# Initial credits on producer/consumer semaphores in both phases, with the matching wait values

A Trainium2 kernel in raw Bass, reviewed for correctness before it was run.

## The reference

~~~python
import numpy as np
import jax
import jax.numpy as jnp
def _softmax(x, axis=-1):
    return jax.nn.softmax(x, axis=axis)
def _gelu(x):
    return jax.nn.gelu(x, approximate=True)
def _silu(x):
    return jax.nn.silu(x)
def _sigmoid(x):
    return jax.nn.sigmoid(x)
def _layernorm(x, axis=-1, eps=1e-5):
    m = jnp.mean(x, axis=axis, keepdims=True)
    v = jnp.var(x, axis=axis, keepdims=True)
    return (x - m) / jnp.sqrt(v + eps)
def _scatter_add(tgt, idx, src, axis=0):
    return tgt.at[idx].add(src)
def _segment_sum(src, seg, n):
    return jax.ops.segment_sum(src, seg, n)
kernel_name = 'mk_conv_preact_d2_conv_nchw64_a99eca'
def setup_inputs(seed: int = 0):
    np.random.seed(seed)
    _w = jnp.asarray
    def _rec_inputs():
        import jax
        import jax.numpy as jnp
        _gk = jax.random.key(seed)
        x = 7.22e-05 + 1 * jax.random.normal(jax.random.fold_in(_gk, 1), (8, 64, 128, 128), jnp.float32)
        return x
    x = _rec_inputs()
    def _L0_conv_setup():
        import jax, jax.numpy as jnp
        import numpy as np
        ATT = 16
        SK = 3
        LK = 13
        LEVELS = 4
        B, C, H, W = (8, 64, 128, 128)
        OUT = 64
        def _conv(x, w, b=None, pad=0, dil=1):
            y = jax.lax.conv_general_dilated(x, w, (1, 1), [(pad, pad), (pad, pad)], rhs_dilation=(dil, dil), dimension_numbers=('NCHW', 'OIHW', 'NCHW'))
            return y if b is None else y + b[None, :, None, None]
        def _conv1x1(x, w, b):
            return jnp.einsum('oc,bchw->bohw', w, x) + b[None, :, None, None]
        def _conv_att2(x, kg_w1, kg_b1, kg_w2, kg_b2, lk_filter, fus_w, fus_b):
            b = x.shape[0]
            f_att, f_idt = (x[:, :ATT], x[:, ATT:])
            pooled = f_att.mean(axis=(2, 3))
            hdn = jax.nn.gelu(pooled @ kg_w1.T + kg_b1, approximate=False)
            ker = (hdn @ kg_w2.T + kg_b2).reshape(b, ATT, 1, SK, SK)
            def dyn(xi, ki):
                return jax.lax.conv_general_dilated(xi[None], ki, (1, 1), [(SK // 2, SK // 2)] * 2, dimension_numbers=('NCHW', 'OIHW', 'NCHW'), feature_group_count=ATT)[0]
            out_dk = jax.vmap(dyn)(f_att, ker)
            out_lk = _conv(f_att, lk_filter, pad=LK // 2)
            out = jnp.concatenate([out_lk + out_dk, f_idt], axis=1)
            return _conv1x1(out, fus_w, fus_b)
        def _msdam(x, ds_w3, ds_b3, ds_w1, ds_b1, kg_w1, kg_b1, kg_w2, kg_b2, lk_filter, fus_w, fus_b, fin_w, fin_b):
            att = lambda t: _conv_att2(t, kg_w1, kg_b1, kg_w2, kg_b2, lk_filter, fus_w, fus_b)
            feats = []
            for i in range(LEVELS):
                y = x
                if i > 0:
                    k = 2 ** i
                    bb, cc, hh, ww = y.shape
                    y = y.reshape(bb, cc, hh // k, k, ww // k, k).mean(axis=(3, 5))
                    d = 2 * (i + 1) + 1
                else:
                    d = 1
                y = jax.nn.relu(_conv(y, ds_w3[i], ds_b3[i], pad=d, dil=d))
                y = _conv1x1(y, ds_w1[i], ds_b1[i])
                feats.append(y)
            out = att(feats[0])
            for i in range(1, LEVELS):
                k = 2 ** i
                out = out + jnp.repeat(jnp.repeat(att(feats[i]), k, axis=2), k, axis=3)
            return _conv1x1(out, fin_w, fin_b)
        key = jax.random.key(seed)
        ks = jax.random.split(key, 8)
        def rn(k, shape, fan_in):
            return jax.random.normal(k, shape, jnp.float32) / np.float32(np.sqrt(fan_in))
        return {'x': jax.random.normal(ks[0], (B, C, H, W), jnp.float32), 'ds_w3': rn(ks[1], (LEVELS, C, C, 3, 3), C * 9), 'ds_b3': jnp.zeros((LEVELS, C), jnp.float32), 'ds_w1': rn(ks[2], (LEVELS, C, C), C), 'ds_b1': jnp.zeros((LEVELS, C), jnp.float32), 'kg_w1': rn(ks[3], (ATT // 2, ATT), ATT), 'kg_b1': jnp.zeros((ATT // 2,), jnp.float32), 'kg_w2': rn(ks[4], (ATT * SK * SK, ATT // 2), ATT // 2), 'kg_b2': jnp.zeros((ATT * SK * SK,), jnp.float32), 'lk_filter': rn(ks[5], (ATT, ATT, LK, LK), ATT * LK * LK), 'fus_w': rn(ks[6], (C, C), C), 'fus_b': jnp.zeros((C,), jnp.float32), 'fin_w': rn(ks[7], (OUT, C), C), 'fin_b': jnp.zeros((OUT,), jnp.float32)}
    _L0_conv_all = _L0_conv_setup()
    _L0_conv_in = {k: v for k, v in _L0_conv_all.items() if k in ('ds_w3', 'ds_b3', 'ds_w1', 'ds_b1', 'kg_w1', 'kg_b1', 'kg_w2', 'kg_b2', 'lk_filter', 'fus_w', 'fus_b', 'fin_w', 'fin_b', )}
    del _L0_conv_all
    def _L1_conv_setup():
        import jax, jax.numpy as jnp
        import numpy as np
        from jax import lax
        DN = ('NCHW', 'OIHW', 'NCHW')
        key = jax.random.key(seed)
        ks = jax.random.split(key, 7)
        B, IC, OC, H, W = (8, 64, 64, 128, 128)
        return {'x': jax.random.normal(ks[0], (B, IC, H, W), jnp.float32), 'w3': jax.random.normal(ks[1], (OC, IC, 3, 3), jnp.float32) * 0.05, 'b3': jax.random.normal(ks[2], (OC,), jnp.float32) * 0.05, 'w5': jax.random.normal(ks[3], (OC, IC, 5, 5), jnp.float32) * 0.05, 'b5': jax.random.normal(ks[4], (OC,), jnp.float32) * 0.05, 'wr': jax.random.normal(ks[5], (OC, 10, 1, 1), jnp.float32) * 0.1, 'br': jax.random.normal(ks[6], (OC,), jnp.float32) * 0.05}
    _L1_conv_all = _L1_conv_setup()
    _L1_conv_in = {k: v for k, v in _L1_conv_all.items() if k in ('w3', 'b3', 'w5', 'b5', 'wr', 'br', )}
    del _L1_conv_all
    return {
        "x": x,
        "L0_conv_ds_w3": _L0_conv_in["ds_w3"],
        "L0_conv_ds_b3": _L0_conv_in["ds_b3"],
        "L0_conv_ds_w1": _L0_conv_in["ds_w1"],
        "L0_conv_ds_b1": _L0_conv_in["ds_b1"],
        "L0_conv_kg_w1": _L0_conv_in["kg_w1"],
        "L0_conv_kg_b1": _L0_conv_in["kg_b1"],
        "L0_conv_kg_w2": _L0_conv_in["kg_w2"],
        "L0_conv_kg_b2": _L0_conv_in["kg_b2"],
        "L0_conv_lk_filter": _L0_conv_in["lk_filter"],
        "L0_conv_fus_w": _L0_conv_in["fus_w"],
        "L0_conv_fus_b": _L0_conv_in["fus_b"],
        "L0_conv_fin_w": _L0_conv_in["fin_w"],
        "L0_conv_fin_b": _L0_conv_in["fin_b"],
        "L1_conv_w3": _L1_conv_in["w3"],
        "L1_conv_b3": _L1_conv_in["b3"],
        "L1_conv_w5": _L1_conv_in["w5"],
        "L1_conv_b5": _L1_conv_in["b5"],
        "L1_conv_wr": _L1_conv_in["wr"],
        "L1_conv_br": _L1_conv_in["br"],
    }
def reference(x, L0_conv_ds_w3, L0_conv_ds_b3, L0_conv_ds_w1, L0_conv_ds_b1, L0_conv_kg_w1, L0_conv_kg_b1, L0_conv_kg_w2, L0_conv_kg_b2, L0_conv_lk_filter, L0_conv_fus_w, L0_conv_fus_b, L0_conv_fin_w, L0_conv_fin_b, L1_conv_w3, L1_conv_b3, L1_conv_w5, L1_conv_b5, L1_conv_wr, L1_conv_br):
    import jax
    import jax.numpy as jnp
    def _L0_conv_ref(x, ds_w3, ds_b3, ds_w1, ds_b1, kg_w1, kg_b1, kg_w2, kg_b2, lk_filter, fus_w, fus_b, fin_w, fin_b):
        import jax, jax.numpy as jnp
        import numpy as np
        ATT = 16
        SK = 3
        LK = 13
        LEVELS = 4
        B, C, H, W = (8, 64, 128, 128)
        OUT = 64
        def _conv(x, w, b=None, pad=0, dil=1):
            y = jax.lax.conv_general_dilated(x, w, (1, 1), [(pad, pad), (pad, pad)], rhs_dilation=(dil, dil), dimension_numbers=('NCHW', 'OIHW', 'NCHW'))
            return y if b is None else y + b[None, :, None, None]
        def _conv1x1(x, w, b):
            return jnp.einsum('oc,bchw->bohw', w, x) + b[None, :, None, None]
        def _conv_att2(x, kg_w1, kg_b1, kg_w2, kg_b2, lk_filter, fus_w, fus_b):
            b = x.shape[0]
            f_att, f_idt = (x[:, :ATT], x[:, ATT:])
            pooled = f_att.mean(axis=(2, 3))
            hdn = jax.nn.gelu(pooled @ kg_w1.T + kg_b1, approximate=False)
            ker = (hdn @ kg_w2.T + kg_b2).reshape(b, ATT, 1, SK, SK)
            def dyn(xi, ki):
                return jax.lax.conv_general_dilated(xi[None], ki, (1, 1), [(SK // 2, SK // 2)] * 2, dimension_numbers=('NCHW', 'OIHW', 'NCHW'), feature_group_count=ATT)[0]
            out_dk = jax.vmap(dyn)(f_att, ker)
            out_lk = _conv(f_att, lk_filter, pad=LK // 2)
            out = jnp.concatenate([out_lk + out_dk, f_idt], axis=1)
            return _conv1x1(out, fus_w, fus_b)
        def _msdam(x, ds_w3, ds_b3, ds_w1, ds_b1, kg_w1, kg_b1, kg_w2, kg_b2, lk_filter, fus_w, fus_b, fin_w, fin_b):
            att = lambda t: _conv_att2(t, kg_w1, kg_b1, kg_w2, kg_b2, lk_filter, fus_w, fus_b)
            feats = []
            for i in range(LEVELS):
                y = x
                if i > 0:
                    k = 2 ** i
                    bb, cc, hh, ww = y.shape
                    y = y.reshape(bb, cc, hh // k, k, ww // k, k).mean(axis=(3, 5))
                    d = 2 * (i + 1) + 1
                else:
                    d = 1
                y = jax.nn.relu(_conv(y, ds_w3[i], ds_b3[i], pad=d, dil=d))
                y = _conv1x1(y, ds_w1[i], ds_b1[i])
                feats.append(y)
            out = att(feats[0])
            for i in range(1, LEVELS):
                k = 2 ** i
                out = out + jnp.repeat(jnp.repeat(att(feats[i]), k, axis=2), k, axis=3)
            return _conv1x1(out, fin_w, fin_b)
        return _msdam(x, ds_w3, ds_b3, ds_w1, ds_b1, kg_w1, kg_b1, kg_w2, kg_b2, lk_filter, fus_w, fus_b, fin_w, fin_b)
    def _L1_conv_ref(x, w3, b3, w5, b5, wr, br):
        import jax, jax.numpy as jnp
        import numpy as np
        from jax import lax
        DN = ('NCHW', 'OIHW', 'NCHW')
        y3 = lax.conv_general_dilated(x, w3, (1, 1), 'SAME', dimension_numbers=DN) + b3[None, :, None, None]
        y5 = lax.conv_general_dilated(x, w5, (1, 1), 'SAME', dimension_numbers=DN) + b5[None, :, None, None]
        B, C, H, W = y3.shape
        P = jnp.pad(y3, ((0, 0), (0, 0), (1, 1), (1, 1)))
        shifts = [P[:, :, 2 - sw:2 - sw + H, 2 - sh:2 - sh + W] for sh in range(3) for sw in range(3)]
        stacked = jnp.stack([y5] + shifts, axis=2)
        out = jnp.einsum('bcghw,cg->bchw', stacked, wr[:, :, 0, 0]) + br[None, :, None, None]
        return out
    def _gn(v, G=32, eps=1e-5):
        B_, C_, H_, W_ = v.shape
        g = v.reshape(B_, G, C_ // G, H_, W_)
        m = jnp.mean(g, axis=(2, 3, 4), keepdims=True)
        s = jnp.var(g, axis=(2, 3, 4), keepdims=True)
        return ((g - m) / jnp.sqrt(s + eps)).reshape(v.shape)
    def _ln_c(v, eps=1e-6):
        m = jnp.mean(v, axis=1, keepdims=True)
        s = jnp.var(v, axis=1, keepdims=True)
        return (v - m) / jnp.sqrt(s + eps)
    def _ln_t(v, eps=1e-5):
        m = jnp.mean(v, axis=-1, keepdims=True)
        s = jnp.var(v, axis=-1, keepdims=True)
        return (v - m) / jnp.sqrt(s + eps)
    def _to_tokens(v):
        B_, C_, H_, W_ = v.shape
        return v.reshape(B_, C_, H_ * W_).transpose(0, 2, 1)
    def _from_tokens(t, like):
        B_, C_, H_, W_ = like.shape
        return t.transpose(0, 2, 1).reshape(B_, C_, H_, W_)
    x = x + _L0_conv_ref(_gn(x), L0_conv_ds_w3, L0_conv_ds_b3, L0_conv_ds_w1, L0_conv_ds_b1, L0_conv_kg_w1, L0_conv_kg_b1, L0_conv_kg_w2, L0_conv_kg_b2, L0_conv_lk_filter, L0_conv_fus_w, L0_conv_fus_b, L0_conv_fin_w, L0_conv_fin_b)
    x = x + _L1_conv_ref(_gn(x), L1_conv_w3, L1_conv_b3, L1_conv_w5, L1_conv_b5, L1_conv_wr, L1_conv_br)
    return x
_drawn_inputs = setup_inputs
def setup_inputs(seed=0):
    import zlib
    import numpy as np
    out = dict(_drawn_inputs(seed))
    spreads = {'L0_conv_ds_b3': (0.0, 0.1),
     'L0_conv_ds_b1': (0.0, 0.1),
     'L0_conv_kg_b1': (0.0, 0.1),
     'L0_conv_kg_b2': (0.0, 0.1),
     'L0_conv_fus_b': (0.0, 0.1),
     'L0_conv_fin_b': (0.0, 0.1)}
    factors = {'L1_conv_b3': 5.014, 'L1_conv_b5': 8.0}
    for name, (base, spread) in spreads.items():
        noise = np.random.default_rng([zlib.crc32(name.encode()), seed]).standard_normal(out[name].shape)
        drawn = base * np.exp(spread * noise) if base else spread * noise
        out[name] = jnp.asarray(drawn.astype(out[name].dtype))
    for name, factor in factors.items():
        out[name] = (out[name] * factor).astype(out[name].dtype)
    return out
~~~

## The kernel before

This version passed the check below.

Parts that the change does not touch are left out, as marked.

~~~python
from contextlib import ExitStack
import numpy as np
import concourse.bass as bass
from concourse import mybir
F32 = mybir.dt.float32
F32R = mybir.dt.float32r
ALU = mybir.AluOpType
ACT = mybir.ActivationFunctionType
AX = mybir.AxisListType
P = 128
B, C, H, W = 8, 64, 128, 128
ATT = 16
NI = C - ATT
LK = 13
LEVELS = 4
EPS = 1e-5
NPAIR = H // 2
NPB, NCB = 7, 4
DYN = [(pb, cb) for pb in (2, 3, 4) for cb in (1, 2)]
ND = len(DYN)
NSTAT = NPB * NCB - ND
SIDE = {1: 64, 2: 32, 3: 16}
DIL = {1: 5, 2: 7, 3: 9}
def slot(dr, dc):
    return (dc // 2) * 4 + dr * 2 + dc % 2
PIX = [(dr, dc) for dr in range(2) for dc in range(4)]
# ... lines 27 to 39 left out
def conv_kernel(nc, x, w3t, w1t, w1, b3, b1, kgw1t, kgb1, kgw2, kgb2, lkt, fus, fusb, fint, finb,
                c3t, c5t, c3b, c5b, wr, wrt, br, tapmask, chmask, slotmask, groupavg, out):
    zs = nc.dram_tensor("z_pooled", (B, C, NPAIR, W // 2), F32)
    with ExitStack() as ctx:
        def sb(name, shape, dt=F32, stack=ctx):
            return stack.enter_context(nc.sbuf_tensor(name, shape, dt))
        def sem(name, stack=ctx):
            return stack.enter_context(nc.semaphore(name))
        def psum(name, shape):
            return ctx.enter_context(nc.psum_tensor(name, shape, F32))
# ... lines 50 to 80 left out
        def alone(eng):
            eng.sem_inc(passed, 1)
        with ExitStack() as st:
            s_ld = sem("s_ld", st)
# ... lines 85 to 115 left out
            NLD = len(loads)
# ... lines 117 to 214 left out
        DSTEPS = 6
# ... lines 216 to 229 left out
        GSTEPS = 6
# ... lines 231 to 273 left out
        with ExitStack() as st:
# ... lines 275 to 302 left out
            NCH = len(chunks)
            MAIN = NCH + 3
            QF = 6
            Q = QF + 24
# ... lines 307 to 382 left out
            qful = s1("qful")
            qfree = s1("qfree")
            r_h = s1("r_h")
            r_l = s1("r_l")
            f_h = s1("f_h")
            f_z = s1("f_z")
# ... lines 389 to 394 left out
            l_h = s1("l_h")
            l_l = s1("l_l")
            zst = s1("zst")
            def nview(a, lv):
                d, n, m = DIL[lv], prow[lv], plen[lv]
                return a[lv][:, d:d + n * m].rearrange("p (r c) -> p r c", c=m)[:, :, 0:SIDE[lv]]
            def edge_fills(lv):
                d, n2, rows = DIL[lv], half[lv], prow[lv]
                fills = [(0, 0, d), (1, n2 + d, rows)]
                if d > n2:
                    fills += [(0, d + 2 * n2, rows), (1, 0, d - n2)]
                return fills
            NFILL = sum(len(edge_fills(lv)) for lv in SIDE)
            assert NFILL == 8
            with nc.Block() as block:
                @block.sync
                def _(sp):
                    sp.sem_inc(bn_done, 2)
                    sp.sem_inc(pl_done, 2)
                    sp.sem_inc(mfree, 2)
                    sp.sem_inc(qfree, 2)
                    sp.sem_inc(r_l, 2)
                    def prep(i):
                        with sp.Fori(0, 8) as t:
                            for h in range(2):
                                sp.wait_ge(bn_done, 16 * i + 2 * t + h + 1)
                                sp.wait_ge(pl_done, 16 * i + 2 * t + h + 1)
                                for r in range(2):
                                    sp.dma_start(xc[r * C:r * C + C, h, :, :],
                                                 x[i, :, bass.ds(t * 8 + (4 * h + r * (H // 2)), 4), :]
                                                 ).then_inc(xc_full[h], 16)
                        sp.wait_ge(p_done, i + 1)
                        for lv in order:
                            d, n2 = DIL[lv], half[lv]
                            k = min(d, n2)
                            sp.dma_start(pl[lv][0:C, d + n2:d + n2 + k, :],
                                         pl[lv][C:P, d:d + k, :]).then_inc(halo, 16)
                            sp.dma_start(pl[lv][C:P, d - k:d, :],
                                         pl[lv][0:C, d + n2 - k:d + n2, :]).then_inc(halo, 16)
                    def store(i):
                        sp.wait_ge(qfree, 2 + Q * (i + 1))
                        alone(sp)
                        for r in range(2):
                            sp.dma_start(zs.ap()[i, :, 32 * r:32 * r + 32, :], z[1][r * C:r * C + C, :, :]).then_inc(zst, 16)
                    prep(0)
                    with sp.Fori(0, B - 1) as i:
                        prep(i + 1)
                        store(i)
                    store(B - 1)
                    sp.wait_ge(zst, 32 * B)
                @block.gpsimd
                def _(pool):
                    def quad_sum(dst, src, k):
                        alone(pool)
                        v = src.rearrange("p (r a) (c b) -> p r a c b", a=2, b=2)
                        pool.tensor_tensor(dst, v[:, :, 0, :, 0], v[:, :, 0, :, 1], ALU.add).then_inc(p_acc, 1)
                        pool.wait_ge(p_acc, k + 1)
                        alone(pool)
                        pool.tensor_tensor(dst, dst, v[:, :, 1, :, 0], ALU.add).then_inc(p_acc, 1)
                        pool.wait_ge(p_acc, k + 2)
                        alone(pool)
                        return pool.tensor_tensor(dst, dst, v[:, :, 1, :, 1], ALU.add)
                    def prep(i):
                        with pool.Fori(0, 8) as t:
                            for h in range(2):
                                pool.wait_ge(xc_full[h], 32 * (8 * i + t + 1))
                                quad_sum(pl[1][:, bass.ds(t * 4 + (DIL[1] + 2 * h), 2), :], xc[:, h, :, :],
                                         i * 36 + t * 4 + 2 * h).then_inc(pl_done, 1)
                        pool.wait_ge(pl_done, 2 + 16 * (i + 1))
                        quad_sum(pl[2][:, DIL[2]:DIL[2] + 16, :], pl[1][:, DIL[1]:DIL[1] + 32, :],
                                 i * 36 + 32).then_inc(p_done2, 1)
                        pool.wait_ge(p_done2, i + 1)
                        quad_sum(pl[3][:, DIL[3]:DIL[3] + 8, :], pl[2][:, DIL[2]:DIL[2] + 16, :],
                                 i * 36 + 34).then_inc(p_done, 1)
                    def body(i, last):
# ... lines 470 to 474 left out
                        for k, (lv, r0, nr) in enumerate(chunks):
                            pool.wait_ge(r_h, NCH * i + k + 1)
                            s = SIDE[lv]
                            pool.tensor_tensor(rl[lv][:, r0:r0 + nr, 2:2 + s],
                                               rf[:, k % 2, 0:nr * s].rearrange("p (r c) -> p r c", c=s),
                                               rh[lv][:, r0:r0 + nr, 2:2 + s].bitcast(F32),
                                               ALU.subtract).then_inc(r_l, 1)
                        pool.wait_ge(qfree, 2 + Q * i + QF)
                        alone(pool)
                        for lv in order:
# ... lines 485 to 497 left out
                def _(act):
                    def body(i, last):
# ... lines 500 to 502 left out
                        for k, (lv, r0, nr) in enumerate(chunks):
                            act.wait_ge(main, MAIN * i + k + 1)
                            act.wait_ge(r_l, NCH * i + k + 1)
                            n = nr * SIDE[lv]
                            act.activation(rf[:, k % 2, 0:n], ps_main[:, k % 2, 0:n], ACT.Relu,
# ... lines 508 to 516 left out
                        for k, lv in enumerate(order):
                            act.wait_ge(main, MAIN * i + NCH + k + 1)
                            act.wait_ge(qfree, 2 + Q * i + QF + 8 * k)
                            n = SIDE[lv] * SIDE[lv] // 8
                            act.activation(lh[:, 0:n], ps_main[:, (NCH + k) % 2, 0:n], ACT.Identity).then_inc(l_h, 1)
# ... lines 522 to 528 left out
                def _(dve):
# ... lines 530 to 553 left out
                    def y_out(i, k):
                        lv = order[k]
                        for p, (dr, dc) in enumerate(PIX):
# ... lines 557 to 561 left out
                            if lv == 3:
                                dve.tensor_copy(dst, src).then_inc(qfree, 1)
                            else:
                                dve.tensor_tensor(dst, src, z[lv + 1][:, :, dc // 2::2], ALU.add).then_inc(qfree, 1)
                    def split_lk(i, k):
                        n = SIDE[order[k]] ** 2 // 8
# ... lines 568 to 574 left out
                    def body(i, last):
# ... lines 576 to 589 left out
                        for k, (lv, hf) in enumerate(fuses):
                            dve.wait_ge(f_h, QF * i + k + 1)
                            n, q = half[lv] // 2, SIDE[lv] // 4
                            p0 = 3 + n * hf
                            ps = ps_q[:, k % 2, 0:n * (q + 2)].rearrange("p (n q) -> p n q", q=q + 2)
                            dve.scalar_tensor_tensor(fl[lv][:, p0:p0 + n, 1:q + 2], ps[:, :, 0:q + 1],
                                                     b1a[:, lv:lv + 1], fh[lv][:, p0:p0 + n, 1:q + 2].bitcast(F32),
                                                     ALU.add, ALU.subtract).then_inc(qfree, 1)
                        chain_dve(dve, i, order, pooled_s, chain, ker_s)
                        dve.wait_ge(ker_s, i + 1)
                        dyn.start(i)
                        dyn_tiles(i, 0)
                        split_lk(i, 0)
                        dyn_tiles(i, 1)
                        y_out(i, 0)
                        split_lk(i, 1)
                        dyn_tiles(i, 2)
                        if not last:
                            dve.wait_ge(n_l, 3 * (i + 1))
                            alone(dve)
                            prep(i + 1)
                        dve.wait_ge(qfree, 2 + Q * i + QF + 8)
                        y_out(i, 1)
                        split_lk(i, 2)
                        dve.wait_ge(qfree, 2 + Q * i + QF + 16)
                        dve.wait_ge(zst, 32 * i)
                        y_out(i, 2)
                    prep(0)
                    with dve.Fori(0, B - 1) as i:
                        body(i, False)
                    body(B - 1, True)
                @block.tensor
                def _(pe):
                    def y_part(i, k):
                        lv = order[k]
                        pe.wait_ge(mfree, 2 + MAIN * i + NCH + k + 1)
                        n, q = half[lv] // 2, SIDE[lv] // 4
                        for p, (dr, dc) in enumerate(PIX):
                            u = QF + 8 * k + p
                            pe.wait_ge(qfree, Q * i + u + 1)
                            o = ps_q[:, u % 2, 0:n * q].rearrange("p (n q) -> p n q", q=q)
                            v = (slice(None), slice(dr, None, 2), slice(2 + dc, 2 + dc + 4 * q - 3, 4))
                            product(pe, o, idt_h[:, lv, :], idt_l[:, lv, :], rh[lv][v], rl[lv][v], True, False)
                            for hf in range(2):
                                g = slice(slot(dr, dc) * P + C * (1 - hf), slot(dr, dc) * P + C * (1 - hf) + P)
                                m = slice(hf * n * q, (hf + 1) * n * q)
                                mm = product(pe, ps_q[:, u % 2, 0:n * q], ga_h[:, g], ga_l[:, g], lh[:, m], ll[:, m],
                                             False, hf == 1)
                            mm.then_inc(qful, 1)
                    def body(i, last):
                        for k, (lv, r0, nr) in enumerate(chunks):
# ... lines 641 to 649 left out
                            mm.then_inc(main, 1)
                        pe.wait_ge(r_l, 2 + NCH * (i + 1))
                        chain_pooled(pe, i, order, sums, chain)
                        for k, lv in enumerate(order):
                            pe.wait_ge(qfree, Q * i + 2 * k + 2)
                            n, q = half[lv] // 2, SIDE[lv] // 4 + 2
                            for j, (dr, dc) in enumerate(PIX):
# ... lines 657 to 683 left out
        NW = NPAIR // 4
        with ExitStack() as st:
# ... lines 686 to 839 left out
            mrow = sb("mrow", [P, W], stack=st)
            rs = sb("rs0", [P, NW], stack=st)
            MAIN, Q = 36, 48
            QY = 2 * NW
            MB, MC = NW, NW + 4
            assert MAIN == MC + NW and Q == QY + 16
            m_cp, e_in = s2("m_cp"), s2("e_in")
            m_row = s2("m_row")
            xw_full = [s2("xw_full0"), s2("xw_full1")]
            res_full = [s2("res_full0"), s2("res_full1")]
            x_n, x_h, x_l = s2("x_n"), s2("x_h"), s2("x_l")
            main, mfree, qful, qfree = s2("main"), s2("mfree"), s2("qful"), s2("qfree")
            r_h, r_l, x_z, f_h, f_z = s2("r_h"), s2("r_l"), s2("x_z"), s2("f_h"), s2("f_z")
            sums = Steps(s2("sums"), 1)
            pooled_s, chain, hdn_s, ker_s = s2("pooled"), s2("chain"), s2("hdn"), s2("ker")
# ... lines 855 to 857 left out
            avg, root = s2("avg"), s2("root")
            y_n, y_h, y_l = s2("y_n"), s2("y_h"), s2("y_l")
            e_mm, e_out = s2("e_mm"), s2("e_out")
            o_row, o_done = s2("o_row"), s2("o_done")
            stored = [s2("stored0"), s2("stored1")]
            xp = x.rearrange("b c (p r) w -> b c p r w", r=2)
            op = out.rearrange("b c (p r) w -> b c p r w", r=2)
            def windows(eng, first, body):
                for w in range(first, 2):
                    body(w, w % 2)
                with eng.Fori(1, NW // 2 - 1) as t:
                    for h in range(2):
                        body(2 * t + h, h)
                for w in range(NW - 2, NW):
                    body(w, w % 2)
            def is_last(w, k):
                return isinstance(w, int) and w + k >= NW
            def is_first(w, k):
                return isinstance(w, int) and w < k
            with nc.Block() as block:
                @block.sync
                def _(sp):
                    sp.sem_inc(mfree, 2)
                    sp.sem_inc(qfree, 2)
                    def load(i, w, h):
                        lo, hi = slice(0, C), slice(C, P)
                        sp.wait_ge(x_n, NW * i if is_first(w, 2) else NW * i + w - 1)
                        alone(sp)
                        full = xw_full[h]
                        if is_first(w, 1):
                            sp.wait_ge(m_row, i + 1)
                            alone(sp)
                            sp.dma_start(xw[lo, h, 0, :], mrow[lo, :]).then_inc(full, 16)
                        else:
                            sp.dma_start(xw[lo, h, 0, :], xp[i, :, 4 * w - 1, 1, :]).then_inc(full, 16)
                        sp.dma_start(xw[lo, h, 1:5, :], xp[i, :, bass.ds(4 * w, 4), 1, :]).then_inc(full, 16)
                        if is_last(w, 1):
                            sp.dma_start(xw[hi, h, 0:4, :], xp[i, :, bass.ds(4 * w, 4), 0, :]).then_inc(full, 16)
                            sp.dma_start(xw[hi, h, 4, :], mrow[hi, :]).then_inc(full, 16)
                        else:
                            sp.dma_start(xw[hi, h, 0:4, :], xp[i, :, bass.ds(4 * w, 4), 0, :]).then_inc(full, 16)
                            sp.dma_start(xw[hi, h, 4, :], xp[i, :, 4 * w + 4, 0, :]).then_inc(full, 16)
                        sp.wait_ge(qfree, Q * i if is_first(w, 2) else Q * i + 2 * w)
                        alone(sp)
                        for r in range(2):
                            hp = slice(r * C, r * C + C)
                            sp.dma_start(xres[hp, h, :, :], xp[i, :, bass.ds(4 * w, 4), r, :]).then_inc(res_full[h], 16)
                            sp.dma_start(zw[hp, h, :, :], zs.ap()[i, :, bass.ds(4 * w, 4), :]).then_inc(res_full[h], 16)
                    with sp.Fori(0, B) as i:
                        windows(sp, 0, lambda w, h: load(i, w, h))
                @block.gpsimd
                def _(pool):
                    def x_low(i, w, h):
                        pool.wait_ge(x_h, NW * i + w + 1)
                        pool.tensor_tensor(xl[:, h, :, 1:1 + W], xnf[:, :, :], xh[:, h, :, 1:1 + W].bitcast(F32),
                                           ALU.subtract).then_inc(x_l, 1)
                    def stage_a(i, w, h):
                        pool.wait_ge(res_full[h], 64 * (8 * i + w // 2 + 1))
                        v = xres[:, h, :, :].rearrange("p a (b c) -> p (a b) c", c=2)
                        zz = zw[:, h, :, :].rearrange("p a b -> p (a b)").unsqueeze(2).to_broadcast([P, 256, 2])
                        pool.tensor_tensor(v, v, zz, ALU.add).then_inc(x_z, 1)
                        pool.wait_ge(r_h, NW * i + w + 1)
                        pool.tensor_tensor(rl[:, h, :, 2:2 + W], rf[:, :].rearrange("p (a b) -> p a b", b=W),
                                           rh[:, h, :, 2:2 + W].bitcast(F32), ALU.subtract).then_inc(r_l, 1)
                        if not is_last(w, 2):
                            x_low(i, w + 2, h)
                    def y_low(i, v, h):
                        pool.wait_ge(y_h, NW * i + v + 1)
                        pool.tensor_tensor(yl[:, h, :, 2:2 + W], xn1[:, :, :], yh[:, h, :, 2:2 + W].bitcast(F32),
                                           ALU.subtract).then_inc(y_l, 1)
                    with pool.Fori(0, B) as i:
                        for w in range(2):
                            x_low(i, w, w)
                        windows(pool, 0, lambda w, h: stage_a(i, w, h))
                        pool.wait_ge(qfree, 2 + Q * i + QY)
                        alone(pool)
                        for t in (fh, fl):
                            pool.memset(t[0:C, 3:3 + NPAIR, 1:2].bitcast(F32), 0.0).then_inc(f_z, 1)
                            pool.memset(t[C:P, 3:3 + NPAIR, 33:34].bitcast(F32), 0.0).then_inc(f_z, 1)
                        pool.wait_ge(f_z, 4 * (i + 1))
                        windows(pool, 0, lambda v, h: y_low(i, v, h))
                @block.scalar
                def _(act):
                    def x_high(i, w, h):
                        act.wait_ge(x_n, NW * i + w + 1)
                        if not is_first(w, 2):
                            act.wait_ge(main, MAIN * i + w - 1)
                        act.activation(xh[:, h, :, 1:1 + W], xnf[:, :, :], ACT.Identity).then_inc(x_h, 1)
                    def f_high(i, w, h):
                        act.wait_ge(qful, Q * i + 2 * w + 1)
                        ps = ps_q[:, 0, 0:136].rearrange("p (n q) -> p n q", q=34)
                        act.activation(fh[:, bass.ds(4 * w + 3, 4), 1:34], ps[:, :, 0:33], ACT.Identity,
                                       bias=b1a[:, 0:1]).then_inc(f_h, 1)
                    def stage_a(i, w, h):
                        act.wait_ge(main, MAIN * i + w + 1)
                        act.wait_ge(r_l, NW * i + w)
                        act.activation(rf[:, :], ps_main[:, h, :], ACT.Relu, bias=b3p[:, 0:1],
                                       accum_out=rs[:, bass.ds(w, 1)]).then_inc(mfree, 1)
                        if not is_first(w, 1):
                            f_high(i, w - 1, 1 - h)
                        if not is_last(w, 2):
                            x_high(i, w + 2, h)
                    def y_high(i, v, h):
                        act.wait_ge(y_n, NW * i + v + 1)
                        if not is_first(v, 2):
                            act.wait_ge(main, MAIN * i + MC + v - 1)
                        act.activation(yh[:, h, :, 2:2 + W], xn1[:, :, :], ACT.Identity).then_inc(y_h, 1)
                    def store(i, v, h):
                        act.wait_ge(o_done, NW * i + v + 1)
                        for r in range(2):
                            act.dma_start(op[i, :, bass.ds(4 * v, 4), r, :],
                                          ot[r * C:r * C + C, h, :, :]).then_inc(stored[h], 16)
                    def stage_c(i, v, h):
                        if not is_last(v, 2):
                            y_high(i, v + 2, h)
                        store(i, v, h)
                    with act.Fori(0, B) as i:
                        for w in range(2):
                            x_high(i, w, w)
                        windows(act, 0, lambda w, h: stage_a(i, w, h))
                        f_high(i, NW - 1, 1)
                        chain_act(act, i, 1, chain, hdn_s)
                        for c in range(4):
                            act.wait_ge(main, MAIN * i + MB + c + 1)
                            if c >= 2:
                                act.wait_ge(qful, Q * i + QY + 4 * (c - 1))
                            act.activation(lh[:, c % 2, :], ps_main[:, c % 2, :], ACT.Identity).then_inc(l_h, 1)
                        group_stats_act(act, stats, i, root)
                        for v in range(2):
                            y_high(i, v, v)
                        windows(act, 0, lambda v, h: stage_c(i, v, h))
                    for h in range(2):
                        act.wait_ge(stored[h], 32 * B * NW // 2)
                @block.vector
                def _(dve):
                    def x_norm(i, w, h):
                        dve.wait_ge(xw_full[h], 64 * (8 * i + w // 2 + 1))
                        dve.wait_ge(x_l, NW * i + w)
                        dve.tensor_scalar(xnf[:, :, :], xw[:, h, :, :], m0[:, 0:1], m0[:, 1:2], ALU.subtract,
                                          ALU.mult).then_inc(x_n, 1)
                    def a_out(i, w, h):
                        dve.wait_ge(f_h, NW * i + w + 1)
                        ps = ps_q[:, 0, 0:136].rearrange("p (n q) -> p n q", q=34)
                        dve.scalar_tensor_tensor(fl[:, bass.ds(4 * w + 3, 4), 1:34], ps[:, :, 0:33], b1a[:, 0:1],
                                                 fh[:, bass.ds(4 * w + 3, 4), 1:34].bitcast(F32), ALU.add,
                                                 ALU.subtract).then_inc(qfree, 1)
                        dve.wait_ge(qful, Q * i + 2 * w + 2)
                        dve.wait_ge(x_z, NW * i + w + 1)
                        dve.scalar_tensor_tensor(x1[:, bass.ds(4 * w + 1, 4), :].rearrange("p a b -> p (a b)"),
                                                 ps_q[:, 1, :], bz[:, 0:1],
                                                 xres[:, h, :, :].rearrange("p a b -> p (a b)"), ALU.add,
                                                 ALU.add).then_inc(qfree, 1)
                    def stage_a(i, w, h):
                        dve.wait_ge(mfree, 2 + MAIN * i + w + 1)
                        if not is_first(w, 2):
                            dve.wait_ge(qful, Q * i + 2 * w - 2)
                        dve.tensor_copy(rh[:, h, :, 2:2 + W],
                                        rf[:, :].rearrange("p (a b) -> p a b", b=W)).then_inc(r_h, 1)
                        if not is_first(w, 1):
                            a_out(i, w - 1, 1 - h)
                        if not is_last(w, 2):
                            x_norm(i, w + 2, h)
                    def low_lk(i, c):
                        dve.wait_ge(l_h, 4 * i + c + 1)
                        dve.tensor_tensor(ll[:, c % 2, :], ps_main[:, c % 2, :], lh[:, c % 2, :].bitcast(F32),
                                          ALU.subtract).then_inc(mfree, 1)
                    def add_attention(i, c):
                        for dc in range(4):
                            dve.wait_ge(qful, Q * i + QY + 4 * c + dc + 1)
                            v = x1[:, 1 + 16 * c:17 + 16 * c, dc::4]
                            dve.tensor_tensor(v, v, ps_q[:, dc % 2, :].rearrange("p (n q) -> p n q", q=32),
                                              ALU.add).then_inc(qfree, 1)
                        dve.wait_ge(qfree, 2 + Q * i + QY + 4 * c + 4)
                        for k in range(4):
                            dve.bn_stats(stat[:, 4 * c + k, :],
                                         x1[:, 1 + 16 * c + 4 * k:5 + 16 * c + 4 * k, :].rearrange("p a b -> p (a b)")
                                         ).then_inc(bn, 1)
                    def y_norm(i, v):
                        dve.wait_ge(y_l, NW * i + v)
                        dve.tensor_scalar(xn1[:, :, :], x1[:, bass.ds(4 * v, 6), :], m1[:, 0:1], m1[:, 1:2],
                                          ALU.subtract, ALU.mult).then_inc(y_n, 1)
                    def stage_c(i, v, h):
                        dve.wait_ge(main, MAIN * i + MC + v + 1)
                        dve.wait_ge(stored[h], 32 * (8 * i + v // 2))
                        o = ot[:, h, :, :]
                        dve.scalar_tensor_tensor(o.rearrange("p a b -> p (a b)"), ps_main[:, h, :], out_b[:, 0:1],
                                                 x1[:, bass.ds(4 * v + 1, 4), :].rearrange("p a b -> p (a b)"),
                                                 ALU.add, ALU.add).then_inc(mfree, 1)
                        dve.wait_ge(mfree, 2 + MAIN * i + MC + v + 1)
                        for first, r, pair in ((True, 0, 0), (False, 1, 3)):
                            if (is_first(v, 1) if first else is_last(v, 1)):
                                hp = slice(r * C, r * C + C)
                                dve.tensor_tensor(o[hp, pair, :], o[hp, pair, :], edge[hp, 0:W],
                                                  ALU.subtract).then_inc(o_row, 1)
                                dve.wait_ge(o_row, 2 * i + r + 1)
                        e = edge[:, W:].rearrange("p (s n) -> p n s", s=2)[:, bass.ds(4 * v, 4), :]
                        dve.tensor_tensor(o[:, :, 0:W:W - 1], o[:, :, 0:W:W - 1], e, ALU.subtract).then_inc(o_done, 1)
                        if not is_last(v, 2):
                            y_norm(i, v + 2)
                    with dve.Fori(0, B) as i:
                        dve.tensor_copy(m0[:, :], gn0[:, bass.ds(i, 1), :].rearrange("p a b -> p (a b)")).then_inc(m_cp, 1)
                        dve.wait_ge(m_cp, i + 1)
                        dve.tensor_scalar(mrow[:, :], zeros[:, 0, :], m0[:, 0:1], None, ALU.add).then_inc(m_row, 1)
                        for w in range(2):
                            x_norm(i, w, w)
                        windows(dve, 0, lambda w, h: stage_a(i, w, h))
                        sums.start(i)
                        sums.done(dve.tensor_reduce(rsum[:, 0:1], rs[:, :], AX.X, ALU.add))
                        a_out(i, NW - 1, 1)
                        chain_dve(dve, i, (0,), pooled_s, chain, ker_s)
                        dve.wait_ge(ker_s, i + 1)
                        dyn.start(i)
                        dynamic_tiles(dve, dyn, kerr[:, 0, :])
                        dve.wait_ge(qfree, 2 + Q * i + QY)
                        low_lk(i, 0)
                        low_lk(i, 1)
# ... lines 1074 to 1084 left out
                        stats.done(dve.tensor_scalar(x1[:, 0:NPAIR + 2:NPAIR + 1, :], zeros[:, :, :], m1[:, 0:1],
                                                     None, ALU.add))
                        stats.wait(dve)
                        y_norm(i, 0)
                        y_norm(i, 1)
                        stats.done(dve.tensor_scalar(colf[:, :, :].rearrange("p s n -> p n s"),
                                                     x1[:, :, 0:W:W - 1], m1[:, 0:1], m1[:, 1:2], ALU.subtract, ALU.mult))
                        for r, pair in ((0, 1), (1, NPAIR)):
                            hp = slice(r * C, r * C + C)
                            ins = dve.tensor_scalar(rowf[hp, 2:2 + W], x1[hp, pair, :], m1[hp, 0:1], m1[hp, 1:2],
                                                    ALU.subtract, ALU.mult)
                            if r == 0:
                                ins.then_inc(e_in, 1)
                            else:
                                stats.done(ins)
                        dve.wait_ge(e_mm, i + 1)
                        dve.tensor_tensor(edge[:, :], ps_edge[:, 0:256], edge_b[:, :], ALU.add).then_inc(e_out, 1)
                        dve.wait_ge(e_out, i + 1)
                        windows(dve, 0, lambda v, h: stage_c(i, v, h))
                @block.tensor
                def _(pe):
                    def conv3(i, w, h):
                        pe.wait_ge(x_l, NW * i + w + 1)
                        pe.wait_ge(mfree, MAIN * i + w + 1)
                        o = ps_main[:, h, :].rearrange("p (a b) -> p a b", b=W)
                        for blk in range(2):
                            for kx in range(3):
                                v = (slice(None), h, slice(blk, blk + 4), slice(kx, kx + W))
                                mm = product(pe, o, t3_h[:, blk, kx, :], t3_l[:, blk, kx, :], xh[v], xl[v],
                                             blk + kx == 0, blk + kx == 3)
                        mm.then_inc(main, 1)
                    def pointwise(i, w, h):
                        pe.wait_ge(r_l, NW * i + w + 1)
                        pe.wait_ge(qfree, Q * i + 2 * w + 1)
                        for dc in range(4):
                            v = (slice(None), h, slice(None), slice(dc, dc + 133, 4))
                            mm = product(pe, ps_q[:, 0, 0:136].rearrange("p (n q) -> p n q", q=34), fa_h[:, dc, :],
                                         fa_l[:, dc, :], rh[v], rl[v], dc == 0, dc == 3)
                        mm.then_inc(qful, 1)
                        pe.wait_ge(qfree, Q * i + 2 * w + 2)
                        v = (slice(None), h, slice(None), slice(2, 2 + W))
                        product(pe, ps_q[:, 1, :].rearrange("p (a b) -> p a b", b=W), idt_h[:, 0, :], idt_l[:, 0, :],
                                rh[v], rl[v], True, True).then_inc(qful, 1)
                    def stage_a(i, w, h):
                        conv3(i, w, h)
                        pointwise(i, w - 1, 1 - h)
                    def attention(i, c):
                        pe.wait_ge(mfree, 2 + MAIN * i + MB + c + 1)
                        for dc in range(4):
                            pe.wait_ge(qfree, Q * i + QY + 4 * c + dc + 1)
                            product(pe, ps_q[:, dc % 2, :], ga_h[:, dc, :], ga_l[:, dc, :], lh[:, c % 2, :],
                                    ll[:, c % 2, :], True, True).then_inc(qful, 1)
                    def conv5(i, v, h):
                        pe.wait_ge(y_l, NW * i + v + 1)
                        pe.wait_ge(mfree, MAIN * i + MC + v + 1)
                        o = ps_main[:, h, :].rearrange("p (a b) -> p a b", b=W)
                        for blk in range(3):
                            for kx in range(5):
                                a = (slice(None), h, slice(blk, blk + 4), slice(kx, kx + W))
                                mm = product(pe, o, c5_h[:, blk, kx, :], c5_l[:, blk, kx, :], yh[a], yl[a],
                                             blk + kx == 0, blk + kx == 6)
                        mm.then_inc(main, 1)
                    with pe.Fori(0, B) as i:
                        conv3(i, 0, 0)
                        windows(pe, 1, lambda w, h: stage_a(i, w, h))
                        chain_pooled(pe, i, (0,), sums, chain)
                        pointwise(i, NW - 1, 1)
                        pe.wait_ge(f_z, 4 * (i + 1))
                        for c in range(4):
                            between = {}
                            if c == 0:
                                between = {4: lambda: chain_hidden(pe, i, 1, pooled_s, chain),
                                           9: lambda: chain_taps(pe, i, 1, hdn_s, chain),
                                           NSTAT: lambda: dyn.at(pe, i, DSTEPS)}
                            pe.wait_ge(mfree, MAIN * i + MB + c + 1)
                            large_filter(pe, ps_main[:, c % 2, :].rearrange("p (n q) -> p n q", q=32), fh, fl,
# ... lines 1161 to 1202 left out
def kernel(x, L0_conv_ds_w3, L0_conv_ds_b3, L0_conv_ds_w1, L0_conv_ds_b1, L0_conv_kg_w1, L0_conv_kg_b1,
# ... lines 1204 to 1227 left out
    for name, v in arrays.items():
        v = np.ascontiguousarray(v)
        feeds["in_" + name] = v
        aps[name] = nc.dram_tensor("in_" + name, v.shape, mybir.dt.from_np(v.dtype), kind="ExternalInput").ap()
    out = nc.dram_tensor("out_0", (B, C, H, W), F32, kind="ExternalOutput").ap()
# ... lines 1233 to 1236 left out
~~~

## The change

The kernel's semaphores count steps across all images, and several first-trip waits ask for a count of zero. This version gives those semaphores a starting credit from the sync engine: 1 for `x_n`, `x_l`, `r_l` and `y_l`, and 16 for `zst` and both `stored`. Every wait on them is raised by the same amount, so each first wait has a real increment behind it. The first-window wait on `qfree` in `load` becomes `Q * i + 1`, which the existing credit of 2 covers.

~~~diff
--- before.py
+++ after.py
@@ -413,8 +413,9 @@
                     sp.sem_inc(pl_done, 2)
                     sp.sem_inc(mfree, 2)
                     sp.sem_inc(qfree, 2)
                     sp.sem_inc(r_l, 2)
+                    sp.sem_inc(zst, 16)
                     def prep(i):
                         with sp.Fori(0, 8) as t:
                             for h in range(2):
                                 sp.wait_ge(bn_done, 16 * i + 2 * t + h + 1)
@@ -440,9 +441,9 @@
                     with sp.Fori(0, B - 1) as i:
                         prep(i + 1)
                         store(i)
                     store(B - 1)
-                    sp.wait_ge(zst, 32 * B)
+                    sp.wait_ge(zst, 16 + 32 * B)
                 @block.gpsimd
                 def _(pool):
                     def quad_sum(dst, src, k):
                         alone(pool)
@@ -611,9 +612,9 @@
                         dve.wait_ge(qfree, 2 + Q * i + QF + 8)
                         y_out(i, 1)
                         split_lk(i, 2)
                         dve.wait_ge(qfree, 2 + Q * i + QF + 16)
-                        dve.wait_ge(zst, 32 * i)
+                        dve.wait_ge(zst, 16 + 32 * i)
                         y_out(i, 2)
                     prep(0)
                     with dve.Fori(0, B - 1) as i:
                         body(i, False)
@@ -878,11 +879,15 @@
                 @block.sync
                 def _(sp):
                     sp.sem_inc(mfree, 2)
                     sp.sem_inc(qfree, 2)
+                    for s in (x_n, x_l, r_l, y_l):
+                        sp.sem_inc(s, 1)
+                    for s in stored:
+                        sp.sem_inc(s, 16)
                     def load(i, w, h):
                         lo, hi = slice(0, C), slice(C, P)
-                        sp.wait_ge(x_n, NW * i if is_first(w, 2) else NW * i + w - 1)
+                        sp.wait_ge(x_n, 1 + NW * i if is_first(w, 2) else NW * i + w)
                         alone(sp)
                         full = xw_full[h]
                         if is_first(w, 1):
                             sp.wait_ge(m_row, i + 1)
@@ -896,9 +901,9 @@
                             sp.dma_start(xw[hi, h, 4, :], mrow[hi, :]).then_inc(full, 16)
                         else:
                             sp.dma_start(xw[hi, h, 0:4, :], xp[i, :, bass.ds(4 * w, 4), 0, :]).then_inc(full, 16)
                             sp.dma_start(xw[hi, h, 4, :], xp[i, :, 4 * w + 4, 0, :]).then_inc(full, 16)
-                        sp.wait_ge(qfree, Q * i if is_first(w, 2) else Q * i + 2 * w)
+                        sp.wait_ge(qfree, Q * i + 1 if is_first(w, 2) else Q * i + 2 * w)
                         alone(sp)
                         for r in range(2):
                             hp = slice(r * C, r * C + C)
                             sp.dma_start(xres[hp, h, :, :], xp[i, :, bass.ds(4 * w, 4), r, :]).then_inc(res_full[h], 16)
@@ -938,9 +943,9 @@
                         windows(pool, 0, lambda v, h: y_low(i, v, h))
                 @block.scalar
                 def _(act):
                     def x_high(i, w, h):
-                        act.wait_ge(x_n, NW * i + w + 1)
+                        act.wait_ge(x_n, NW * i + w + 2)
                         if not is_first(w, 2):
                             act.wait_ge(main, MAIN * i + w - 1)
                         act.activation(xh[:, h, :, 1:1 + W], xnf[:, :, :], ACT.Identity).then_inc(x_h, 1)
                     def f_high(i, w, h):
@@ -949,9 +954,9 @@
                         act.activation(fh[:, bass.ds(4 * w + 3, 4), 1:34], ps[:, :, 0:33], ACT.Identity,
                                        bias=b1a[:, 0:1]).then_inc(f_h, 1)
                     def stage_a(i, w, h):
                         act.wait_ge(main, MAIN * i + w + 1)
-                        act.wait_ge(r_l, NW * i + w)
+                        act.wait_ge(r_l, NW * i + w + 1)
                         act.activation(rf[:, :], ps_main[:, h, :], ACT.Relu, bias=b3p[:, 0:1],
                                        accum_out=rs[:, bass.ds(w, 1)]).then_inc(mfree, 1)
                         if not is_first(w, 1):
                             f_high(i, w - 1, 1 - h)
@@ -986,14 +991,14 @@
                         for v in range(2):
                             y_high(i, v, v)
                         windows(act, 0, lambda v, h: stage_c(i, v, h))
                     for h in range(2):
-                        act.wait_ge(stored[h], 32 * B * NW // 2)
+                        act.wait_ge(stored[h], 16 + 32 * B * NW // 2)
                 @block.vector
                 def _(dve):
                     def x_norm(i, w, h):
                         dve.wait_ge(xw_full[h], 64 * (8 * i + w // 2 + 1))
-                        dve.wait_ge(x_l, NW * i + w)
+                        dve.wait_ge(x_l, NW * i + w + 1)
                         dve.tensor_scalar(xnf[:, :, :], xw[:, h, :, :], m0[:, 0:1], m0[:, 1:2], ALU.subtract,
                                           ALU.mult).then_inc(x_n, 1)
                     def a_out(i, w, h):
                         dve.wait_ge(f_h, NW * i + w + 1)
@@ -1032,14 +1037,14 @@
                             dve.bn_stats(stat[:, 4 * c + k, :],
                                          x1[:, 1 + 16 * c + 4 * k:5 + 16 * c + 4 * k, :].rearrange("p a b -> p (a b)")
                                          ).then_inc(bn, 1)
                     def y_norm(i, v):
-                        dve.wait_ge(y_l, NW * i + v)
+                        dve.wait_ge(y_l, NW * i + v + 1)
                         dve.tensor_scalar(xn1[:, :, :], x1[:, bass.ds(4 * v, 6), :], m1[:, 0:1], m1[:, 1:2],
                                           ALU.subtract, ALU.mult).then_inc(y_n, 1)
                     def stage_c(i, v, h):
                         dve.wait_ge(main, MAIN * i + MC + v + 1)
-                        dve.wait_ge(stored[h], 32 * (8 * i + v // 2))
+                        dve.wait_ge(stored[h], 16 + 32 * (8 * i + v // 2))
                         o = ot[:, h, :, :]
                         dve.scalar_tensor_tensor(o.rearrange("p a b -> p (a b)"), ps_main[:, h, :], out_b[:, 0:1],
                                                  x1[:, bass.ds(4 * v + 1, 4), :].rearrange("p a b -> p (a b)"),
                                                  ALU.add, ALU.add).then_inc(mfree, 1)
@@ -1103,9 +1108,9 @@
                         windows(dve, 0, lambda v, h: stage_c(i, v, h))
                 @block.tensor
                 def _(pe):
                     def conv3(i, w, h):
-                        pe.wait_ge(x_l, NW * i + w + 1)
+                        pe.wait_ge(x_l, NW * i + w + 2)
                         pe.wait_ge(mfree, MAIN * i + w + 1)
                         o = ps_main[:, h, :].rearrange("p (a b) -> p a b", b=W)
                         for blk in range(2):
                             for kx in range(3):
@@ -1113,9 +1118,9 @@
                                 mm = product(pe, o, t3_h[:, blk, kx, :], t3_l[:, blk, kx, :], xh[v], xl[v],
                                              blk + kx == 0, blk + kx == 3)
                         mm.then_inc(main, 1)
                     def pointwise(i, w, h):
-                        pe.wait_ge(r_l, NW * i + w + 1)
+                        pe.wait_ge(r_l, NW * i + w + 2)
                         pe.wait_ge(qfree, Q * i + 2 * w + 1)
                         for dc in range(4):
                             v = (slice(None), h, slice(None), slice(dc, dc + 133, 4))
                             mm = product(pe, ps_q[:, 0, 0:136].rearrange("p (n q) -> p n q", q=34), fa_h[:, dc, :],
@@ -1134,9 +1139,9 @@
                             pe.wait_ge(qfree, Q * i + QY + 4 * c + dc + 1)
                             product(pe, ps_q[:, dc % 2, :], ga_h[:, dc, :], ga_l[:, dc, :], lh[:, c % 2, :],
                                     ll[:, c % 2, :], True, True).then_inc(qful, 1)
                     def conv5(i, v, h):
-                        pe.wait_ge(y_l, NW * i + v + 1)
+                        pe.wait_ge(y_l, NW * i + v + 2)
                         pe.wait_ge(mfree, MAIN * i + MC + v + 1)
                         o = ps_main[:, h, :].rearrange("p (a b) -> p a b", b=W)
                         for blk in range(3):
                             for kx in range(5):
~~~

## The check

The check is the build for the chip, then a run in the instruction-level simulator with its race detector on. The run must end, and the outputs must be finite and agree with the reference within bounds. The ways it can end:

A. it passes
B. a data race: two accesses to the same memory (SBUF, PSUM or DRAM) that nothing orders, a PSUM bank conflict among them
C. a semaphore race: a wait that different increments can meet, or an increment or clear that is not ordered with a wait and can change what the wait sees
D. deadlock or hang: instructions wait on each other for ever, whether the build finds the cycle, the simulator stops, or the run times out
E. NaN or inf turns up in an output or on the way
F. wrong values: finite, but they differ from the reference by more than the check allows
G. a read of memory that was never written or still holds another tile's data, or an access out of bounds
H. the build refuses the kernel: no space, an operand or instruction that the hardware rules do not allow, or a check of the builder such as low-precision accumulation
I. the chip stops the program with an error

## The review, before the run

The data path, tiles and PSUM banks do not change. The risk is a wait left on the old scale, a credit unordered with later increments, or a credit the hardware or builder rejects.

**Counts, phase 2 (NW = 16, Q = 48, MAIN = 36)**
- `x_n`: after `x_norm(i, w)` the value is 1 + 16i + w + 1. `x_high` waits for `NW * i + w + 2`, an exact match. `load` needs `x_norm(w-2)`, value 16i + w, and waits for `NW * i + w`. For w = 0 and 1 it waits for `1 + NW * i`, all of the previous image. The conditional parses as `(1 + NW * i) if … else (NW * i + w)`.
- `x_l`: after `x_low(i, w)` the value is 16i + w + 2, and `conv3` waits for that. `x_norm` waits for 16i + w + 1, so the previous low part has finished reading `xnf`. Exact.
- `r_l`: ACT waits for 16i + w + 1 before overwriting `rf`, and `pointwise` waits for 16i + w + 2. Exact.
- `y_l`: `y_norm` waits for +1 and `conv5` for +2. Exact.
- `stored[h]`: each h gets 8 windows per image, two DMAs of 16 each. DVE waits for `16 + 32 * (8 * i + v // 2)`, so both earlier stores from that half of `ot` have landed. The final wait is 16 + 2048. Exact.
- `qfree`: credit 2 plus 48 per image. For i = 0 the wait for 1 is met by the SP's own `sp.sem_inc(qfree, 2)`. For i ≥ 1, 48i + 1 needs all but the last `add_attention` increment of the previous image. That is one more than before, well after the last `a_out` reading `xres`. Nothing in that attention pass needs `load(i)`, so no cycle forms.

**Counts, phase 1**
- `zst`: credit 16, then 32 per image. DVE waits for `16 + 32 * i` before `y_out(i, 2)` rewrites `z[1]`, so store i-1 is complete.
- The closing SP wait is 16 + 256 = 272, every store. Leaving it at 256 would have let phase 2 read `zs` early, but it was raised.

**Order of the credits**
- All credits precede the first `dma_start` in the SP's program. DVE's first `x_n` increment follows `xw_full`, which comes from such a DMA.
- `x_l` increments follow `x_h`, which follows `x_n`. `r_l` increments follow `res_full` and `r_h`. `y_l` comes later still.
- ACT's stores follow `o_done`, which follows DVE's wait for `stored[h] >= 16`. The first `zst` DMA is issued by the SP itself, after its credit.
- So no credit can arrive late and stand in for a real increment. `mfree` and `qfree` already used this pattern.

**Deadlock**
- Every first wait is met by the credit alone: `x_n` 1, `x_l` 1, `r_l` 1, `y_l` 1, `stored` 16, `zst` 16. Later waits are the old ones shifted by a constant.

**Reuse, reads, numerics**
- Each buffer keeps the same distance between producer and consumer. No new read, index or dtype appears, and the arithmetic is unchanged.
- Wait expressions keep the integer-plus-loop-variable form already used, such as `2 + Q * i + QF`. No extra wait is placed before any instruction.

**Least trust**
- The 16-credits on `zst` and `stored` deserve the least. The Trainium skill, page "DMA: Bandwidth & Descriptors", advises a dedicated semaphore per DMA use that is zero at first use. Here an engine credit and DMA completions share one.
- The reason for care is partial completion counts. All waits stay multiples of 16 and need every issued DMA in full, and no DMA is in flight on the semaphore when the credit lands. Only a builder rule against mixing would bite, and no line shown implies one.
- A user of a shifted semaphore in the omitted lines is the other doubt. All visible users moved consistently.

A 0.80, B 0.04, C 0.06, D 0.03, E 0.005, F 0.01, G 0.01, H 0.04, I 0.005

Forecast: A.

## The result

The version passed the check.

## Which parts matter

Each of these was run through the same check:

- the change without its part at lines 615 to 884 (from `dve.wait_ge(zst, 32 * i)`) of the kernel before: failed with a semaphore race ("SemaphoreRace: DVE (I-1661) waits for semaphore $144 p1_zst >= 224, which can be met by SP (I-633) (incremented it to 224) and also by SP (I-638) (incremented it to 240): on hardware the wait may pass after either.")
- the change without its part at lines 900 to 953 (from `sp.wait_ge(qfree, Q * i if is_first(w, 2) else Q * i + 2 * w)`) of the kernel before: read memory that it had not written, or went out of bounds ("RuntimeError: Attempt to read data for sbuf tensor xnf (id: 119) accessed memory that's potentially conflicting with /   - s31 (line 45, ")
- the change without its part at lines 1107 to 1138 (from `pe.wait_ge(x_l, NW * i + w + 1)`) of the kernel before: failed with a data race ("RaceCondition: Single-core race (core 0) / WRITE(xh) without proper synchronization with prior op READ(xh) which is PE instruction #6545, but this WRITE is only synchronized with PE instructions through #6542. / Prior Instruction I-5224 :  PE Matmult out=[dt.float32@ps_main_set:[[1024, 128], [1, 512]]] in=[dt.float32r@xh_set:[[1300, 128], [130, 4], [1, 128]], dt.float32r@t3_l_set:[[768, 128], [1, 128]]] start_tensor_calc=False stop_tensor_calc=False tile_size=(128, 128) tile_position=(0, 0) ")

## Why

The change raises the zero point of seven semaphores and raises the waits on them by the same amount. It holds because each raised wait still names the same increment as before. The earlier version passed without these credits, so the runs do not show the credits to be necessary. They show that credits and waits must move together.

**`zst`, tested.** The SP adds 16, and each `store` adds two increments of 16. After k complete stores the value is 16 + 32k, so `dve.wait_ge(zst, 16 + 32 * i)` passes once `store(i-1)` has fully landed.
- The first run left out the raised DVE wait, the phase-2 credits and the raised `x_n` wait in `load`. It stopped on `p1_zst >= 224`, met by increments to 224 and to 240.
- Six stores give 208. The two DMAs of `store(6)` give 224 and 240.
- The old wait `32 * i` is 224 at i = 7, so `y_out` could rewrite `z[1]` with one half still being read out.
- The next store cannot fill the count early: `sp.wait_ge(qfree, 2 + Q * (i + 1))` needs increments that DVE makes after its `zst` wait.

**`x_n`, tested.** With the credit, `x_norm(i, w)` brings the count to 16i + w + 2, which is what `act.wait_ge(x_n, NW * i + w + 2)` asks.
- The second run left this wait, the ACT `r_l` wait and the first-window `qfree` wait on their old values. It failed on a read of `xnf`.
- On the old scale, `x_high(0, 0, 0)` asks for 1, and the credit alone meets that before `x_norm` has written `xnf`. The message names no trip, but this fits it.

**`x_l`, tested.** After `x_low(i, w)` the count is 16i + w + 2, and `conv3` waits for that.
- The third run left the three PE waits low by one. It reported a write of `xh` unordered with an earlier PE read using `t3_l`, an operand of `conv3`.
- One too low, `conv3(w)` may start when only the window before it is ready or, for the very first window, on the credit alone. `x_high(w)` waits on `main` only from window 2 on, and then only for `conv3(w-2)`, so that wait does not order its write with the early read. The message does not give the window.

**By count only; not run alone.**
- `r_l` and `y_l` follow the `x_l` pattern: +1 before the single buffer `rf` or `xn1` is rewritten, +2 before PE reads.
- `stored[h]` stands at 16 + 32(8i + v // 2) when all earlier stores from that half are done. The next store waits for `o_done`, which DVE signals after that wait.
- `Q * i + 1` on `qfree` gains no credit; it is stricter by one. At i = 0 the existing 2 covers it. Later it needs 47 of the previous image's 48 increments, and none of those needs `load(i)`.

**Credit order.** In each block the SP issues its credits before its first DMA. In phase 2 the first `x_n` increment needs `xw_full` from such a DMA, and the other increments follow from it, so a credit cannot come late and replace a real step.

**Not settled.** Each part left out held several edits, and only the first failure is shown. Dropping the closing waits, the DVE `x_l`, `y_l` and `stored` waits, or the `qfree` edit alone was not run.

## On a chip

The Trainium skill, page "DMA: Bandwidth & Descriptors", says a DMA semaphore should be dedicated and must be 0 at its first DMA use, yet `zst` and both `stored` hold 16 from `sem_inc` when their first DMA is issued. The simulator accepted that; nothing shown tells how a chip treats it.

## The review in hindsight

The forecast was right. What decided it was counting each semaphore's value after the producing step and matching it with every wait shown, then tracing each credit to a point before the first real increment. The failing runs agree with those counts on `zst`, `x_n` and `x_l`.

Two phrases are loose. "All waits stay multiples of 16 and need every issued DMA in full" rests on its second half only: the old `32 * i` is also a multiple of 16, and the first run failed on it because 224 falls between the two DMAs of one store. "Later waits are the old ones shifted by a constant" reads as if each shift had a new credit behind it, but the `qfree` wait is raised by 1 without one and so is tightened; the review did handle that wait correctly elsewhere.

"Only a builder rule against mixing would bite" also leaves out the chip, although the page it cites speaks of the value at first DMA use.

## What to carry to other kernels

When a semaphore gets a starting credit, list every wait on it and recompute the value after each producing step. A wait left on the old scale can pass early; the three runs above, each with such waits left in, ended in a semaphore race, a bad read and a data race. Where one step makes several DMA increments, check that each wait falls on the sum after the last of them, and that no later DMA on that semaphore can already be in flight before those have landed; being a multiple of 16 is not enough. The pass in the simulator does not show that a chip accepts a credit on a semaphore that DMAs increment, and the page named above asks for 0 at first DMA use. Check also that the credit is ordered before the first real increment.
